# A change to a kernel

A Trainium2 kernel in raw Bass. Each change is traced through the code before it is run; then its result is given, and at the end why.

## The inputs

From the reference program:

~~~python
kernel_name = 'mk_lm_tower_d1_tok_ids1024_r4_bd6b4f'
~~~

The reference program's inputs, by name, type and shape:

~~~text
x: int32 [64, 128]
L0_tok_tw0: float32 [64, 256]
L0_tok_tw1: float32 [448, 256]
L0_tok_tw2: float32 [3584, 256]
L0_tok_tw3: float32 [46161, 256]
L0_tok_ts0: float32 [1, 256]
L0_tok_ts1: float32 [1, 256]
L0_tok_ts2: float32 [1, 256]
L0_tok_ts3: float32 [1, 256]
L0_attn_norm1_w: float32 [256]
L0_attn_in_proj_w: float32 [1064, 256]
L0_attn_conv_w: float32 [544, 1, 4]
L0_attn_conv_b: float32 [544]
L0_attn_A_param: float32 [8, 16]
L0_attn_dt_bias: float32 [8]
L0_attn_D_skip: float32 [8]
L0_attn_out_proj_w: float32 [256, 512]
L0_attn_out_proj_b: float32 [256]
L0_attn_norm2_w: float32 [256]
L0_attn_fc1_w: float32 [1024, 256]
L0_attn_fc1_b: float32 [1024]
L0_attn_fc2_w: float32 [256, 1024]
L0_attn_fc2_b: float32 [256]
L0_ffn_weight_int8: int8 [256, 256]
L0_ffn_weight_scale: float32 [256, 1]
L0_ffn_bias: float32 [256]
~~~

## The kernel

This version passes the check below. Parts that the changes do not touch are left out, as marked.

~~~python
from contextlib import ExitStack
import concourse.bass as bass
from concourse import mybir
from concourse.alu_op_type import AluOpType as ALU
ACT = mybir.ActivationFunctionType
AX = mybir.AxisListType
F32 = mybir.dt.float32
BF16 = mybir.dt.bfloat16
I32 = mybir.dt.int32
I8 = mybir.dt.int8
P = 128
SEQS, LEN, D = 64, 128, 256
# ... lines 13 to 23 left out
CH = 2
CL = LEN // CH
# ... lines 26 to 45 left out
        self.sem, self.per = sem, per
    def at(self, g, k=None):
        return g * self.per + (self.per if k is None else k)
def build(nc, a, out):
    with ExitStack() as ctx:
# ... lines 51 to 66 left out
        causal = sb("causal", [P, CH, CL])
# ... lines 68 to 103 left out
        with ExitStack() as part:
# ... lines 105 to 135 left out
            def _(sp):
# ... lines 137 to 141 left out
                for n, (src, np_, nr, _) in enumerate(tiles):
# ... lines 143 to 194 left out
            def _(dve):
# ... lines 196 to 230 left out
                for n, (_, np_, nr, tier) in enumerate(tiles):
# ... lines 232 to 297 left out
        X2 = sb("X2", [P, CL, 2, LANES])
        Gs = sb("Gs", [P, CL + 1, 2, LANES])
        stp = sb("stp", [P, 2, LANES])
        rm = sb("rm", [P, CL, LANES])
# ... lines 302 to 304 left out
        bk = sb("bk", [P, CL, LANES])
# ... lines 306 to 309 left out
        qbd = [sb(f"qbd{i}", [P, CH, 4, CL]) for i in range(2)]
        MT = [sb(f"MT{i}", [P, CH, 4, CL]) for i in range(2)]
        uT = sb("uT", [P, UT, TOK])
        utok = sb("utok", [P, G, DIN])
        sz = sb("sz", [P, UT, TOK])
        gl = [sb(f"gl{i}", [P, TOK]) for i in range(LEAD)]
        ssq = sb("ssq", [P, 6, G])
        half = sb("half", [P, G])
        eps5 = sb("eps5", [P, G])
        eps6 = sb("eps6", [P, G])
        st3 = sb("st3", [P, G, 6])
        mv3 = sb("mv3", [P, G, 2])
        mx3 = sb("mx3", [P, G])
        scan_rows = nc.dram_tensor("scan_rows", (SMALL, TOK), F32, kind="Internal").ap()
        begun = sem("begun")
        quant = signal("quant", 5 * G)
        bn = signal("bn", G)
        ln = signal("ln", 6)
        xr_ready = signal("xr_ready", G)
        xr_T = signal("xr_T", KD)
        xT_ready = signal("xT_ready", KD)
        small_mm = signal("small_mm", 1)
        tap0 = signal("tap0", 1)
        dt_in = signal("dt_in", 2)
        cv = signal("cv", TAPS - 1)
        bc_silu = signal("bc_silu", 1)
        bc_sq = signal("bc_sq", 1)
        dt_act = signal("dt_act", 2)
        ss_mm = signal("ss_mm", 1)
        nrm_act = signal("nrm_act", 2)
        nrm_dve = signal("nrm_dve", 3)
        d_ready = signal("d_ready", 1)
        bc_ready = signal("bc_ready", 1)
        d_stored = signal("d_stored", 16)
        bc_stored = signal("bc_stored", 16)
        d_in = signal("d_in", 16 * 4 * HG)
        b_in = signal("b_in", 16 * 2 * 4)
        c_in = signal("c_in", 16 * 2 * 4)
        x_ready = signal("x_ready", 4)
        bk_ready = signal("bk_ready", HG)
        rec = signal("rec", 2 * CL)
        sq_ready = signal("sq_ready", 1)
        kq = signal("kq", 11)
        inverted = signal("inverted", 1)
        k_ready = signal("k_ready", 3)
        q_ready = signal("q_ready", HG)
        u_mm = signal("u_mm", UT)
        u_tap0 = signal("u_tap0", UT)
        u_cv = signal("u_cv", UT * (TAPS - 1))
        u_ready = signal("u_ready", UT)
        z_mm = signal("z_mm", UT)
        z_ready = signal("z_ready", UT)
        u_T = signal("u_T", G)
        utok_ready = signal("utok_ready", G)
        stats_held = signal("stats_held", 2)
        xl_dve = signal("xl_dve", G)
        xl_ready = signal("xl_ready", 1)
        qbd_ready = signal("qbd_ready", 4 * HG * G)
        s_mm = signal("s_mm", HG * G)
        m_ready = signal("m_ready", HG * G)
        y_mm = signal("y_mm", HG * G)
        gate1 = signal("gate1", UT)
        yg_ready = signal("yg_ready", UT)
        o_mm = signal("o_mm", 2)
        x2_ready = signal("x2_ready", 2)
        ssq_ready = signal("ssq_ready", G)
        rsq = signal("rsq", 12)
        xm_ready = signal("xm_ready", G)
        xm_T = signal("xm_T", KD)
        xmT_ready = signal("xmT_ready", KD)
        f1_mm = signal("f1_mm", FT)
        gelu = signal("gelu", FT)
        f2_mm = signal("f2_mm", FT + 1)
        hx = signal("hx", 2)
        h2_ready = signal("h2_ready", 2)
        stats3 = signal("stats3", G)
        bn3 = signal("bn3", G)
        mu3_ready = signal("mu3_ready", 1)
        ln3 = signal("ln3", 2)
        x3 = signal("x3", G)
        mx = signal("mx", 2)
        def since(g, n=1):
# ... lines 392 to 401 stand in the diff
                lambda j: dve.tensor_scalar(v(j), v(j), tk(2, j), tk(3, j), ALU.min, ALU.max),
# ... lines 403 to 413 stand in the diff
                dve.bn_stats(st[:, j, :], rows(g, j))
            dve.drain()
            for j in range(G):
                dve.bn_aggr(mv[:, j, :], st[:, j, :]).then_inc(bn.sem, 1)
        def pool_norm_factors(pool, g):
            pool.wait_ge(bn.sem, bn.at(g))
            var = mv[:, :, 1]
            if since(g):
                pool.wait_ge(stats_held.sem, stats_held.at(g - 1))
                pool.wait_ge(xr_ready.sem, xr_ready.at(g - 1))
            pool.tensor_tensor(lnst[:, 0, :], var, eps5[:], ALU.add).then_inc(ln.sem, 1)
            pool.wait_ge(ln.sem, ln.at(g, 1))
            pool.tensor_tensor(lnst[:, 1, :], lnst[:, 0, :], half[:, 0:G], ALU.pow).then_inc(ln.sem, 1)
            pool.wait_ge(ln.sem, ln.at(g, 2))
            pool.tensor_tensor(lnst[:, 2, :], lnst[:, 1, :], lnst[:, 1, :], ALU.mult).then_inc(ln.sem, 1)
            pool.wait_ge(ln.sem, ln.at(g, 3))
            pool.tensor_tensor(lnst[:, 3, :], lnst[:, 2, :], var, ALU.mult).then_inc(ln.sem, 1)
            pool.wait_ge(ln.sem, ln.at(g, 4))
            pool.tensor_tensor(lnst[:, 3, :], lnst[:, 3, :], eps6[:], ALU.add).then_inc(ln.sem, 1)
            pool.wait_ge(ln.sem, ln.at(g, 5))
            pool.tensor_tensor(lnst[:, 4, :], lnst[:, 3, :], half[:, 0:G], ALU.pow).then_inc(ln.sem, 1)
        def dve_rms_rows(dve, g):
            if since(g):
                dve.wait_ge(xr_T.sem, xr_T.at(g - 1))
            if since(g, 3):
                dve.wait_ge(xm_T.sem, xm_T.at(g - 3))
            dve.wait_ge(ln.sem, ln.at(g))
            for j in range(G):
                dve.tensor_scalar(xr[:, j, :], rows(g, j), mv[:, j, 0:1], lnst[:, 1, j:j + 1],
                                  ALU.subtract, ALU.mult).then_inc(x3r.sem, 1)
            for j in range(G):
                dve.wait_ge(x3r.sem, x3r.at(g, j + 1))
                dve.tensor_scalar(xr[:, j, :], xr[:, j, :], lnst[:, 4, j:j + 1], None, ALU.mult) \
                    .then_inc(xr_ready.sem, 1)
        x3r = signal("xr_ln", G)
        def pe_transpose_rows(pe, g):
            pe.wait_ge(xr_ready.sem, xr_ready.at(g))
            if since(g, 2):
                pe.wait_ge(utok_ready.sem, utok_ready.at(g - 2))
            elif since(g):
                pe.wait_ge(bc_ready.sem, bc_ready.at(0))
                pe.wait_ge(d_ready.sem, d_ready.at(0))
            for k in range(KD):
                for j in range(G):
                    last = pe.transpose(tb[k][:, j * LEN:(j + 1) * LEN], xr[:, j, k * P:(k + 1) * P], ident[:])
                last.then_inc(xr_T.sem, 1)
        def act_rows_T(act, g):
            if since(g):
                act.wait_ge(z_mm.sem, z_mm.at(g - 1))
            for k in range(KD):
                act.wait_ge(xr_T.sem, xr_T.at(g, k + 1))
                act.activation(xT[:, k, :], tb[k][:, :], ACT.Copy).then_inc(xT_ready.sem, 1)
        def project(pe, dst, c0, c1, done):
            for k in range(KD):
                last = pe.matmul(dst, w_in[:, k, c0:c1], xT[:, k, :], start=(k == 0), stop=(k == KD - 1))
            last.then_inc(done, 1)
        def pe_small(pe, g):
            pe.wait_ge(xT_ready.sem, xT_ready.at(g))
            project(pe, tb[0][0:SMALL, :], 2 * DIN, 2 * DIN + SMALL, small_mm.sem)
        BC = slice(0, 2 * NST)
        DT = slice(2 * NST, SMALL)
        def act_small_in(act, g):
            ps = tb[0]
            act.wait_ge(small_mm.sem, small_mm.at(g))
            act.activation(bc[BC, :], ps[BC, :], ACT.Identity, bias=c("bc_bias", 0, BC), scale=c("bc_tap", TAPS - 1, BC)) \
                .then_inc(tap0.sem, 1)
            act.activation(bc[DT, :], ps[DT, :], ACT.Identity, bias=c("dt_bias", 0, DT)).then_inc(dt_in.sem, 1)
            act.activation(bsq[DT, :], ps[DT, :], ACT.Abs, bias=c("dt_bias", 0, DT)).then_inc(dt_in.sem, 1)
        def act_small_silu(act, g):
            act.wait_ge(cv.sem, cv.at(g))
            act.activation(bc[BC, :], bc[BC, :], ACT.Silu).then_inc(bc_silu.sem, 1)
            act.wait_ge(bc_silu.sem, bc_silu.at(g))
            act.activation(bsq[BC, :], bc[BC, :], ACT.Square).then_inc(bc_sq.sem, 1)
            act.wait_ge(dt_in.sem, dt_in.at(g))
            act.activation(bsq[DT, :], bsq[DT, :], ACT.Exp, scale=-1.0).then_inc(dt_act.sem, 1)
            act.wait_ge(dt_act.sem, dt_act.at(g, 1))
            act.activation(bsq[DT, :], bsq[DT, :], ACT.Ln, bias=1.0).then_inc(dt_act.sem, 1)
        def act_small_norm(act, g):
            act.wait_ge(ss_mm.sem, ss_mm.at(g))
            act.activation(nrm[:], tb[1][BC, :], ACT.Ln, bias=c("eps6", 0, BC)).then_inc(nrm_act.sem, 1)
# ... lines 494 to 507 left out
        def dve_d(dve, g):
            if since(g):
# ... lines 510 to 513 left out
        def dve_bc(dve, g):
            if since(g):
                dve.wait_ge(bc_stored.sem, bc_stored.at(g - 1))
            dve.wait_ge(nrm_act.sem, nrm_act.at(g))
            dve.scalar_tensor_tensor(bsq[BC, :], nrm[:], -0.5, nrm[:], ALU.mult, ALU.mult).then_inc(nrm_dve.sem, 1)
            dve.wait_ge(nrm_dve.sem, nrm_dve.at(g, 1))
            dve.scalar_tensor_tensor(bsq[BC, :], tb[1][BC, :], 1e-6, bsq[BC, :], ALU.add, ALU.mult) \
                .then_inc(nrm_dve.sem, 1)
            dve.wait_ge(nrm_dve.sem, nrm_dve.at(g, 2))
            dve.scalar_tensor_tensor(nrm[:], bsq[BC, :], 1.5, nrm[:], ALU.add, ALU.mult).then_inc(nrm_dve.sem, 1)
            dve.wait_ge(nrm_dve.sem, nrm_dve.at(g, 3))
            dve.tensor_tensor(bcd[BC, :], bc[BC, :], nrm[:], ALU.mult).then_inc(bc_ready.sem, 1)
        def sp_replicate(sp, g):
            sp.wait_ge(d_ready.sem, d_ready.at(g))
            if since(g):
# ... lines 529 to 538 left out
            if since(g):
# ... lines 540 to 543 left out
            if since(g):
# ... lines 545 to 549 left out
        def act_rep(act, g):
            if since(g):
# ... lines 552 to 558 left out
        def dve_bk(dve, g, hg):
            if hg == 0:
                if since(g):
# ... lines 562 to 567 left out
        def pool_recurrence(pool, g, steps):
            if steps[0] == 0:
                pool.wait_ge(x_ready.sem, x_ready.at(g))
                if since(g):
                    pool.wait_ge(kq.sem, kq.at(g - 1))
                    pool.wait_ge(k_ready.sem, k_ready.at(g - 1))
            for t in steps:
                if t:
                    pool.wait_ge(rec.sem, rec.at(g, 2 * t))
                pool.tensor_tensor(stp[:], Gs[:, t, ::-1, :], X2[:, t, :, :], ALU.mult).then_inc(rec.sem, 1)
                pool.wait_ge(rec.sem, rec.at(g, 2 * t + 1))
                pool.tensor_tensor(Gs[:, t + 1, :, :], Gs[:, t, :, :], stp[:], ALU.add).then_inc(rec.sem, 1)
        def act_squares(act, g):
            act.wait_ge(rec.sem, rec.at(g))
            act.wait_ge(bk_ready.sem, bk_ready.at(g))
            act.activation(X2[:, :, :, :], Gs[:, 1:, :, :], ACT.Square, scale=DOWN40).then_inc(sq_ready.sem, 1)
        def first(ap):
            return ap.rearrange("p t (s c) -> p c s t", c=CH)[:, 0]
        def second(ap):
            return ap.rearrange("p t (s c) -> p c s t", c=CH)[:, 1]
        def dve_keys(dve, g):
            dve.wait_ge(sq_ready.sem, sq_ready.at(g))
            dve.tensor_tensor(rm[:], X2[:, :, 0, :], X2[:, :, 1, :], ALU.add).then_inc(kq.sem, 1)
            if since(g):
                dve.wait_ge(s_mm.sem, s_mm.at(g - 1))
            dve.tensor_tensor(Kf[:, :, 0:CL], first(bk[:]), first(Gs[:, 0:CL, 1, :]), ALU.mult).then_inc(k_ready.sem, 1)
            dve.tensor_tensor(Kf[:, :, P + CL:2 * P], second(bk[:]), second(Gs[:, 0:CL, 1, :]), ALU.mult) \
# ... lines 595 to 597 left out
            dve.reciprocal(rm_end[:], lane0(rm[:, CL - 1, :])).then_inc(kq.sem, 1)
            dve.wait_ge(kq.sem, kq.at(g, 2))
            dve.scalar_tensor_tensor(ends[:, 0, :], lane0(Gs[:, CL, 1, :]), DOWN80, rm_end[:],
                                     ALU.mult, ALU.mult).then_inc(kq.sem, 1)
            dve.scalar_tensor_tensor(ends[:, 1, :], lane0(Gs[:, CL, 0, :]), DOWN80, rm_end[:],
                                     ALU.mult, ALU.mult).then_inc(kq.sem, 1)
            dve.wait_ge(c_in.sem, c_in.at(g))
            if since(g):
                dve.wait_ge(qbd_ready.sem, qbd_ready.at(g - 1))
            for hg in range(HG):
                dve.tensor_tensor(Qf[:, hg, :].rearrange("p (s t) -> p s t", t=CL),
                                  Gs[:, 1:, 0, hg * SC:(hg + 1) * SC].rearrange("p t s -> p s t"),
                                  c_rep[:].rearrange("p (s t) -> p s t", t=CL), ALU.mult).then_inc(kq.sem, 1)
# ... lines 611 to 618 left out
            t1 = X2[:].rearrange("p t a l -> p (t a l)")[:, 0:2 * SC * CL].rearrange("p (a s t) -> p a s t", a=2, s=SC)
            bcast = lambda i: ends[:, i, :].unsqueeze(2).to_broadcast([P, SC, CL])
            dve.tensor_tensor(t1[:, 0], first(Gs[:, 0:CL, 1, :]), bcast(2), ALU.mult).then_inc(kq.sem, 1)
            dve.tensor_tensor(t1[:, 1], first(Gs[:, 0:CL, 0, :]), bcast(3), ALU.mult).then_inc(kq.sem, 1)
# ... lines 623 to 625 left out
            dve.tensor_tensor(Kf[:, :, P:P + CL], first(bk[:]), t1[:, 0], ALU.mult).then_inc(k_ready.sem, 1)
        def dve_inverse(dve, g):
            dve.reciprocal(rm[:], rm[:]).then_inc(inverted.sem, 1)
        def dve_queries(dve, g):
            dve.wait_ge(inverted.sem, inverted.at(g))
            for hg in range(HG):
                q = Qf[:, hg, :].rearrange("p (s t) -> p s t", t=CL)
                dve.scalar_tensor_tensor(q, rm[:, :, hg * SC:(hg + 1) * SC].rearrange("p t s -> p s t"), DOWN80, q,
                                         ALU.mult, ALU.mult).then_inc(q_ready.sem, 1)
        def pe_u(pe, g):
            for f in range(UT):
                if since(g):
                    pe.wait_ge(gate1.sem, gate1.at(g - 1, f + 1))
                project(pe, pj[f][:, :], DIN + f * P, DIN + (f + 1) * P, u_mm.sem)
        def act_u_tap0(act, g):
            for f in range(UT):
                act.wait_ge(u_mm.sem, u_mm.at(g, f + 1))
                if since(g):
# ... lines 644 to 669 left out
        def act_silu_z(act, g, tiles):
            if tiles[0] == 0 and since(g):
# ... lines 672 to 686 left out
        def act_utok(act, g):
            if since(g):
# ... lines 689 to 692 left out
        def dve_hold_stats(dve, g):
            if since(g):
# ... lines 695 to 698 left out
        def dve_layer_norm(dve, g):
            dve.wait_ge(stats_held.sem, stats_held.at(g))
            if since(g):
# ... lines 702 to 710 left out
        def act_q_blocks(act, g, which):
            if which[0] == 0:
                act.wait_ge(q_ready.sem, q_ready.at(g))
                if since(g):
                    act.wait_ge(s_mm.sem, s_mm.at(g - 1))
            for i in which:
# ... lines 717 to 724 left out
        def pe_scores(pe, g, i):
# ... lines 726 to 730 left out
            elif since(g):
                pe.wait_ge(h2_ready.sem, h2_ready.at(g - 1, i + 1))
            for ch in range(CH):
                last = pe.matmul(sbk[i % 2][:, ch * 4 * CL:(ch + 1) * 4 * CL], Kf[:, hg * G + j, ch * P:(ch + 1) * P],
                                 qbd[i % 2][:, ch, :, :], start=True, stop=True)
            last.then_inc(s_mm.sem, 1)
        def dve_mask(dve, g, i):
# ... lines 738 to 740 left out
            elif since(g):
                dve.wait_ge(y_mm.sem, y_mm.at(g - 1))
            dve.tensor_tensor(MT[i % 2][:], sbk[i % 2][:, :].rearrange("p (c h t) -> p c h t", c=CH, h=4),
                              causal[:].unsqueeze(2).to_broadcast([P, CH, 4, CL]), ALU.mult).then_inc(m_ready.sem, 1)
        def pe_scan_out(pe, g, i):
            hg, j = divmod(i, G)
            pe.wait_ge(m_ready.sem, m_ready.at(g, i + 1))
            if i == 0:
                pe.wait_ge(utok_ready.sem, utok_ready.at(g))
                pe.wait_ge(z_ready.sem, z_ready.at(g))
                if since(g):
# ... lines 752 to 781 left out
        def act_sum_squares(act, g, n):
            if n == 0 and since(g):
# ... lines 784 to 824 left out
                act.activation(mT[:, k, :], sbk[k][:, :], ACT.Copy).then_inc(xmT_ready.sem, 1)
        def pe_fc1(pe, g, n, scanned):
            if n == 0:
                pe.wait_ge(xmT_ready.sem, xmT_ready.at(g))
            if n < 4:
                if scanned is not None:
                    pe.wait_ge(z_ready.sem, z_ready.at(scanned, n + 1))
            else:
                pe.wait_ge(gelu.sem, gelu.at(g, n - 3))
            for k in range(KD):
                last = pe.matmul(pj[n % 4][:, :], w_fc1[:, k, n * P:(n + 1) * P], mT[:, k, :],
                                 start=(k == 0), stop=(k == KD - 1))
            last.then_inc(f1_mm.sem, 1)
        def act_gelu(act, g, n):
            act.wait_ge(f1_mm.sem, f1_mm.at(g, n + 1))
            if n >= LEAD:
                act.wait_ge(f2_mm.sem, f2_mm.at(g, n - LEAD + 1))
            elif since(g):
                act.wait_ge(f2_mm.sem, f2_mm.at(g - 1))
            act.activation(gl[n % LEAD][:], pj[n % 4][:, :], ACT.Gelu_apprx_tanh, bias=c("fc1_bias", n)) \
                .then_inc(gelu.sem, 1)
        def pe_fc2(pe, g, n):
            if n == 0:
                pe.wait_ge(x2_ready.sem, x2_ready.at(g))
            pe.wait_ge(gelu.sem, gelu.at(g, n + 1))
            for j in range(G):
                last = pe.matmul(sbk[j // 2][:, (j % 2) * D:(j % 2 + 1) * D], gl[n % LEAD][:, j * LEN:(j + 1) * LEN],
                                 w_fc2[:, n, :], start=(n == 0 and j % 2 == 0), stop=(n == FT - 1),
                                 skip_group_check=True)
                if n == FT - 1 and j == 1:
                    last.then_inc(f2_mm.sem, 1)
            last.then_inc(f2_mm.sem, 1)
        def pool_residual(pool, g):
            pool.wait_ge(x2_ready.sem, x2_ready.at(g))
            pool.tensor_tensor(rows(g, 0, G), rows(g, 0, G), xl[:].rearrange("p j c -> p (j c)"), ALU.add) \
                .then_inc(hx.sem, 1)
            pool.drain()
            pool.tensor_tensor(rows(g, 0, G).rearrange("p (j c) -> p j c", j=G),
                               rows(g, 0, G).rearrange("p (j c) -> p j c", j=G),
                               fc2_b[:].unsqueeze(1).to_broadcast([P, G, D]), ALU.add).then_inc(hx.sem, 1)
        def dve_h2(dve, g):
            dve.wait_ge(hx.sem, hx.at(g))
            for n in range(2):
                dve.wait_ge(f2_mm.sem, f2_mm.at(g, FT + n))
                dve.tensor_tensor(rows(g, 2 * n, 2), sbk[n][:, :], rows(g, 2 * n, 2), ALU.add) \
                    .then_inc(h2_ready.sem, 1)
        def dve_stats3(dve, g, j):
            if j == 0:
                dve.drain()
            dve.bn_stats(st3[:, j, :], rows(g, j)).then_inc(stats3.sem, 1)
        def dve_mean3(dve, g):
            dve.drain()
            for j in range(G):
                dve.bn_aggr(mv3[:, j, :], st3[:, j, :]).then_inc(bn3.sem, 1)
            dve.wait_ge(bn3.sem, bn3.at(g))
            dve.tensor_copy(mu3[:, bass.ds(g * G, G)], mv3[:, :, 0]).then_inc(mu3_ready.sem, 1)
        def pool_rstd3(pool, g):
            pool.wait_ge(bn3.sem, bn3.at(g))
            if since(g):
                pool.wait_ge(ln3.sem, ln3.at(g - 1))
            pool.tensor_tensor(lnst[:, 5, :], mv3[:, :, 1], eps5[:], ALU.add).then_inc(ln3.sem, 1)
            pool.wait_ge(ln3.sem, ln3.at(g, 1))
            pool.tensor_tensor(rs3[:, bass.ds(g * G, G)], lnst[:, 5, :], half[:, 0:G], ALU.pow).then_inc(ln3.sem, 1)
        def dve_max3(dve, g, staged):
            dve.wait_ge(q_ready.sem, q_ready.at(staged))
            dve.wait_ge(ln3.sem, ln3.at(g))
            dve.wait_ge(mu3_ready.sem, mu3_ready.at(g))
            tmp3 = rm[:].rearrange("p t l -> p (t l)").rearrange("p (j c) -> p j c", j=G)
            for j in range(G):
                dve.tensor_scalar(tmp3[:, j, :], rows(g, j), mu3[:, bass.ds(g * G + j, 1)],
                                  rs3[:, bass.ds(g * G + j, 1)], ALU.subtract, ALU.mult).then_inc(x3.sem, 1)
            dve.wait_ge(x3.sem, x3.at(g))
            dve.tensor_reduce(mx3[:], tmp3, AX.X, ALU.max, apply_absolute_value=True).then_inc(mx.sem, 1)
            dve.wait_ge(mx.sem, mx.at(g, 1))
            dve.tensor_tensor(gmax[:], gmax[:], mx3[:], ALU.max).then_inc(mx.sem, 1)
        def turns(eng, turn):
            turn(0, True, False, False, True)
            turn(1, True, True, False, True)
            with eng.Fori(2, GROUPS - 1) as g:
                turn(g, True, True, True, True)
# ... lines 905 to 910 stand in the diff
                for f in range(UT):
                    if first and f == 2:
                        pe_transpose_rows(pe, g)
                    if second:
                        pe_z(pe, p, f)
                if third:
                    pe_mlp_T(pe, m)
                if first:
                    pe_small(pe, g)
                for n in range(FT + LEAD):
                    if third and n < FT:
                        pe_fc1(pe, m, n, p if second else None)
                    if second and n == FT + 1:
                        pe_u_T(pe, p, g if first else None, 0)
                        pe_u_T(pe, p, g if first else None, 1)
                    if third and n >= LEAD:
                        pe_fc2(pe, m, n - LEAD)
                    if first and n == 4:
                        pe_ss(pe, g)
                if second:
                    pe_u_T(pe, p, g if first else None, 2)
                    pe_u_T(pe, p, g if first else None, 3)
                    for i in range(HG * G):
                        pe_scores(pe, p, i)
                        if i:
                            pe_scan_out(pe, p, i - 1)
                    pe_scan_out(pe, p, HG * G - 1)
                if first:
                    pe_u(pe, g)
                if second:
                    pe_out(pe, p)
            turns(pe, turn)
        def act_turn(act):
            def turn(g, first, second, third, nxt):
                p, m = g - 1, g - 2
                if second:
                    act_silu_z(act, p, (0, 1))
                if third:
                    act_rms_rows(act, m, g if first else None)
                if second:
                    act_silu_z(act, p, (2,))
                if first:
                    act_rows_T(act, g)
                if second:
# ... lines 955 to 966 stand in the diff
                    if first and n == 3:
                        act_small_norm(act, g)
                    if first and n == 6:
                        act_rep(act, g)
                if second:
                    act_q_blocks(act, p, range(2))
                    act_utok(act, p)
                    act_q_blocks(act, p, range(2, HG * G))
                if first:
                    act_u_tap0(act, g)
                if first:
                    act_silu_u(act, g, (0, 1))
                if second:
                    act_sum_squares(act, p, 0)
                if first:
                    act_silu_u(act, g, (2,))
                if second:
                    act_sum_squares(act, p, 1)
                if first:
                    act_silu_u(act, g, (3,))
            turns(act, turn)
        def dve_turn(dve):
# ... lines 989 to 995 stand in the diff
                    dve_keys(dve, p)
                if first:
                    dve_d(dve, g)
                if second:
# ... lines 1000 to 1020 stand in the diff
                        dve_mean3(dve, m)
                if second:
                    dve_gate(dve, p)
                if first:
                    dve_conv_u(dve, g, (0, 1))
                if nxt:
                    dve_rms_rows(dve, g + 1)
                if second:
                    dve_x2(dve, p, 0)
                if first:
                    dve_conv_u(dve, g, (2,))
                if second:
                    dve_x2(dve, p, 1)
                if first:
                    dve_conv_u(dve, g, (3,))
                if second:
                    dve_rms(dve, p)
                if third:
                    dve_max3(dve, m, p if second else GROUPS - 1)
            dve_quantise(dve, 0)
            dve_row_stats(dve, 0)
            dve_rms_rows(dve, 0)
            turns(dve, turn)
        def pool_turn(pool):
            def turn(g, first, second, third, nxt):
                p, m = g - 1, g - 2
                if third:
# ... lines 1048 to 1057 stand in the diff
                    pool_recurrence(pool, g, range(CL // 2, CL))
            pool_norm_factors(pool, 0)
            turns(pool, turn)
        with nc.Block() as block:
            @block.sync
            def _(sp):
                def turn(g, first, second, third, nxt):
                    if first:
                        sp_replicate(sp, g)
                turns(sp, turn)
            @block.tensor
            def _(pe):
                pe_turn(pe)
            @block.scalar
            def _(act):
                act_turn(act)
            @block.vector
            def _(dve):
                dve.tensor_copy(Gs[:, 0, 0, :], c("part0").to_broadcast([P, LANES]))
                dve.tensor_copy(Gs[:, 0, 1, :], c("part1").to_broadcast([P, LANES]))
                dve.memset(Kf[:], 0.0)
                dve.memset(qbd[0][:], 0.0)
                dve.memset(qbd[1][:], 0.0)
                dve.memset(eps5[:], 1e-5)
                dve.memset(eps6[:], 1e-6)
                dve.memset(half[:], -0.5).then_inc(begun, 1)
                dve_turn(dve)
            @block.gpsimd
            def _(pool):
                pool.wait_ge(begun, 1)
                pool_turn(pool)
        stage.close()
        with ExitStack() as part:
            def tmp(name, shape, dt=F32):
                return part.enter_context(nc.sbuf_tensor(name, shape, dt))
            f32q = [tmp(f"f32q{i}", [P, G, D]) for i in range(2)]
            whole = [tmp(f"whole{i}", [P, G, D], BF16) for i in range(2)]
            wholeT = [tmp(f"wholeT{i}", [P, KD, TOK], BF16) for i in range(2)]
            accT = [tmp(f"accT{i}", [P, KD, TOK]) for i in range(2)]
            res = [tmp(f"res{i}", [P, G, D]) for i in range(2)]
            rs_q = tmp("rs_q", [P, SEQS])
            xmax = tmp("xmax", [P, 8])
            q_cols = tmp("q_cols", [P, 2, KD])
            shift = tmp("shift", [P, 2])
            q_cols_in = sem("q_cols_in")
            gm_max, gm_T, xs_step = sem("gm_max"), sem("gm_T"), sem("xs_step")
            rq = signal("rq", G)
            rounded = signal("rounded", 2)
            whole_ready = signal("whole_ready", 1)
            whole_T = signal("whole_T", 1)
            wT_ready = signal("wT_ready", 1)
            acc_mm = signal("acc_mm", KD)
            accT_ready = signal("accT_ready", KD)
            out_T = signal("out_T", 2)
            res_ready = signal("res_ready", 2)
            stored = [signal(f"stored{i}", 16) for i in range(2)]
            out_v = out.rearrange("b t c -> t b c")
            block = part.enter_context(nc.Block())
            def twice(eng, body):
                body(0, 0, 0)
                body(1, 1, 0)
                with eng.Fori(1, GROUPS // 2) as i:
                    body(i * 2, 0, i)
                    body(i * 2 + 1, 1, i)
            def later(i):
                return not isinstance(i, int) or i > 0
            @block.sync
            def _(sp):
                def store(g, b, i):
                    sp.wait_ge(res_ready.sem, res_ready.at(g))
                    sp.dma_start(out_v[:, bass.ds(g * G, G), :], res[b][:]).then_inc(stored[b].sem, 16)
                sp.dma_start(q_cols[:], a["q_cols"]).then_inc(q_cols_in, 16)
                twice(sp, store)
                for b in range(2):
                    sp.wait_ge(stored[b].sem, stored[b].at(GROUPS // 2 - 1))
            @block.tensor
            def _(pe):
                pe.wait_ge(gm_max, 1)
                pe.transpose(bank[0][0:1, 0:P], xmax[:, 0:1], ident[:]).then_inc(gm_T, 1)
                pe.wait_ge(gm_max, 2)
# ... lines 1138 to 1254 left out
def kernel(x, L0_tok_tw0, L0_tok_tw1, L0_tok_tw2, L0_tok_tw3, L0_tok_ts0, L0_tok_ts1, L0_tok_ts2, L0_tok_ts3,
# ... lines 1256 to 1292 left out
    s, t = np.arange(P)[:, None, None], np.arange(LEN).reshape(1, CH, CL)
# ... lines 1294 to 1321 left out
~~~

## The check

Each version is built for the chip and then run in the instruction-level simulator with its race detector on. The run must end, and the outputs must be finite and agree with the reference within bounds. A version can fail by a data race, a semaphore race, a deadlock, NaN or inf, wrong values, a read of memory that it has not written, or a refusal by the build. The simulator fills memory that was never written with NaN and refuses most reads of bytes that still belong to an earlier tile.

## Change 1, to the kernel above

~~~diff
--- before.py
+++ after.py
@@ -392,10 +392,10 @@
             return not isinstance(g, int) or g >= n
         def chunks(ap):
             return ap.rearrange("p (s t) -> p t s", t=CL)
-        def dve_quantise(dve, g):
+        def dve_quantise(dve, g, which=range(5)):
             tk = lambda i, j: tok[:, i, bass.ds(g * G + j, 1)]
             v = lambda j: MT[j // 2][:].rearrange("p c h t -> p (c h t)")[:, (j % 2) * D:(j % 2 + 1) * D]
-            if since(g, 3):
+            if which[0] == 0 and since(g, 3):
                 dve.wait_ge(y_mm.sem, y_mm.at(g - 3))
             steps = (
                 lambda j: dve.tensor_scalar(v(j), rows(g, j), tk(0, j), MAGIC, ALU.mult, ALU.add),
@@ -403,11 +403,11 @@
                 lambda j: dve.tensor_scalar(v(j), v(j), MAGIC, tk(1, j), ALU.subtract, ALU.mult),
                 lambda j: dve.tensor_tensor(v(j), v(j), rows(g, j), ALU.subtract),
                 lambda j: dve.scalar_tensor_tensor(rows(g, j), v(j), tk(4, j), rows(g, j), ALU.mult, ALU.add))
-            for n, step in enumerate(steps):
+            for n in which:
                 for j in range(G):
                     if n and j % 2 == 0:
                         dve.wait_ge(quant.sem, quant.at(g, (n - 1) * G + j + 2))
-                    step(j).then_inc(quant.sem, 1)
+                    steps[n](j).then_inc(quant.sem, 1)
         def dve_row_stats(dve, g):
             dve.drain()
             for j in range(G):
@@ -905,6 +905,7 @@
             turn(GROUPS - 1, True, True, True, False)
             turn(GROUPS, False, True, True, False)
             turn(GROUPS + 1, False, False, True, False)
+        QA, RS, SQ = 3, 2, 0
         def pe_turn(pe):
             def turn(g, first, second, third, nxt):
                 p, m = g - 1, g - 2
@@ -955,12 +956,14 @@
                     act_silu_z(act, p, (3,))
                 if third:
                     act_mlp_T(act, m)
+                if second and SQ < 0:
+                    act_squares(act, p)
                 if first:
                     act_small_in(act, g)
                 for n in range(FT):
                     if third:
                         act_gelu(act, m, n)
-                    if second and n == 0:
+                    if second and n == SQ:
                         act_squares(act, p)
                     if first and n == 1:
                         act_small_silu(act, g)
@@ -989,7 +992,7 @@
             def turn(g, first, second, third, nxt):
                 p, m = g - 1, g - 2
                 if nxt:
-                    dve_quantise(dve, g + 1)
+                    dve_quantise(dve, g + 1, range(0, QA))
                 if first:
                     dve_conv_small(dve, g)
                 if second:
@@ -1000,21 +1003,25 @@
                     dve_layer_norm(dve, p)
                 if first:
                     dve_hold_stats(dve, g)
+                if second:
+                    dve_inverse(dve, p)
+                if first:
+                    dve_bc(dve, g)
+                if second:
+                    dve_queries(dve, p)
                 if nxt:
-                    dve_row_stats(dve, g + 1)
-                if second:
-                    dve_inverse(dve, p)
-                if first:
-                    dve_bc(dve, g)
-                if second:
-                    dve_queries(dve, p)
+                    dve_quantise(dve, g + 1, range(QA, 5))
                 if third:
                     dve_h2(dve, m)
+                if second and nxt:
+                    dve.wait_ge(quant.sem, quant.at(g + 1))
                 for i in range(HG * G):
                     if second:
                         dve_mask(dve, p, i)
                     if third and i < G:
                         dve_stats3(dve, m, i)
+                    if nxt and i == RS:
+                        dve_row_stats(dve, g + 1)
                     if first and i in (G, G + 1):
                         dve_bk(dve, g, i - G)
                     if third and i == G + 2:
@@ -1048,10 +1055,10 @@
                     pool_residual(pool, m)
                 if second:
                     pool_out_bias(pool, p)
+                if first:
+                    pool_recurrence(pool, g, range(0, CL // 2))
                 if nxt:
                     pool_norm_factors(pool, g + 1)
-                if first:
-                    pool_recurrence(pool, g, range(0, CL // 2))
                 if third:
                     pool_rstd3(pool, m)
                 if first:
~~~

### Trace

1. Hunks in order.
 - `dve_quantise` gains `which`; only the slice starting at 0 keeps the `y_mm` wait; steps go through `steps[n]`. Touches `MT[0..1]`, rows(g+1), `quant`.
 - `QA, RS, SQ = 3, 2, 0` are defined.
 - ACT: a `SQ < 0` branch, and `n == SQ` in place of `n == 0`.
 - DVE turn: quantise runs as 0..2 at the head.
 - DVE turn: steps 3..4 follow `dve_queries`; a `quant` wait follows `dve_h2`; `dve_row_stats` moves into the mask loop at i == 2. Touches `MT`, `st`, `mv`, `bn`.
 - Pool: the first half of `pool_recurrence` now precedes `pool_norm_factors(g + 1)`. Touches `lnst`, `Gs`, `stp`, `ln`, `rec`.

2. Quantise counts. `quant` has per = 5*G, and G = 4 follows from four slots in two MT buffers, so per = 20. For group g+1 the base is 20(g+1). Steps 0, 1, 2 give 12 increments; steps 3, 4 give 8. The second slice at n = 3, j = 0 waits for base + 2*4 + 0 + 2 = 10, and j = 2 waits for 12; both come from the first slice, earlier on this queue. n = 4 waits for 14 and 16, met by step 3. The call for group 0 uses `range(5)` and all five steps. The total per group stays 20, so the counts agree and no increment is lost.

3. Does skipping the `y_mm` wait in the second slice expose MT? The first slice for group g+1 in turn g waits `y_mm.at(g - 2)`, the group scanned in the previous turn. At g = 0 and 1, `since` is false for groups 1 and 2, and no scan ran before turn 1. At g = 2 the wait is for group 0; at g = GROUPS-2 it is for group GROUPS-4. The next scan's MT writer is `dve_mask(p, 0)` in this same turn, later on the DVE queue. So the wait from the first slice still covers the second.

4. MT must now survive from step 2 to step 3. Between them come `dve_conv_small`, `dve_keys`, `dve_d`, `dve_layer_norm`, `dve_hold_stats`, `dve_inverse`, `dve_bc` and `dve_queries`. The printed ones use `rm`, `Kf`, `Qf`, `ends`, `X2`, `bsq`, `nrm`, `bcd`; none names MT. Bodies of conv_small, d, layer_norm and hold_stats, and parts of keys, are left out, so their scratch cannot be read. The printed lines show no writer of MT there.

5. Could `dve_mask(p, 0)` overwrite MT[0] while step 4 still reads it? The Trainium skill's Vector engine page says the drain between operations is not a visibility fence, but shows this for a read after a write; for this overwrite I look for a wait or an explicit drain as well. Formerly the drain in `dve_row_stats` stood in between. Now `if second and nxt: dve.wait_ge(quant.sem, quant.at(g + 1))` waits for 20(g+2): at g = 1, 60, reached only when all of step 4 for group 2 is complete. For g = 0 no mask runs; for g >= GROUPS-1 no quantise runs. Every combination is covered.

6. Row statistics read rows(g+1), which step 4 writes. `dve_row_stats` begins with `dve.drain()`, also in turn 0 where the new wait is skipped. The loop `for i in range(HG * G)` is unconditional, so i == 2 is reached in turn 0; rows(g+1) has no other printed writer in this interval. The `bn_stats` to `bn_aggr` order has its second drain. `st` and `st3` are separate buffers, so interleaving with `dve_stats3` at i = 0..3 shares nothing. Stats3's opening drain at j = 0 still follows h2.

7. `mv` is overwritten later than before. `dve_hold_stats(g)` is still earlier on DVE, and the opening drain of row_stats finishes it. Pool's reads of `mv` for group g ended before `ln` reached its value, and `dve_rms_rows(g)` waited for that in the previous turn. Closed by `dve.wait_ge(ln.sem, ln.at(g))`.

8. Pool's `lnst`. `pool_norm_factors(g + 1)` still waits `bn.at(g+1)`, `stats_held.at(g)`, `xr_ready.at(g)`. Each internal dependency keeps its `ln` wait. Recurrence uses `stp`, `Gs`, `X2`, disjoint from `lnst`. At the seam, the second half starts at t = CL//2 = 32 with `rec.at(g, 64)`, met by step 31, so inserting norm_factors between halves breaks nothing.

9. Is there a cycle now? `dve_rms_rows(g+1)` needs `ln(g+1)`, which sits behind Pool steps 0..31. Those need `x_ready(g)`, `kq(g-1)`, `k_ready(g-1)`. The last two come from `dve_keys(p)`, near the head of the DVE turn. `act_rep` for x sits at n = 6 in the ACT loop and follows replication on SP, which needs `d_ready`. `dve_d` and `dve_bc` precede the mask loop. ACT's `act_small_norm` at n = 3 needs `ss_mm`, issued by PE at n = 4. None requires `bn(g+1)` or DVE work past `dve_rms_rows`. Parts of `act_rep` and `sp_replicate` are left out, but those bodies are unchanged.

10. The other direction: `bn(g+1)` now waits behind masks 0..2. These need `s_mm(p)`, hence `qbd_ready` from ACT after its gelu loop, hence `q_ready(p)`, already issued by DVE before. They also need `f2_mm(m)` and `hx(m)` through `dve_h2`; `pool_residual` is first in Pool's turn, ahead of recurrence. Scan output needs `z_ready`, `utok_ready`. None waits for `ln(g+1)`. `pool_rstd3(m)` then waits `bn3`, issued at i = 6, which does not need Pool. The graph has no printed cycle.

11. ACT: `SQ < 0` is false and `n == SQ` is n == 0, so its order is unchanged. `dve_inverse`, `dve_bc`, `dve_queries` keep their mutual order; `inverted` and `q_ready` still precede their waiters.

12. Weighing: the riskiest access is the mask write into MT over quantised scratch, closed by the added `quant.at(g + 1)` wait. The row-stats read is closed by its drain, and the Pool move finds no cycle. The residual doubt is an omitted body using MT in step 4's gap. The forecast is a pass.

Verdict before the run: it passes the check (chance of passing: 90 in 100).

### Result

The version passed the check.

## Why change 1 passed

A near version failed with a data race:

~~~text
RaceCondition: Single-core race (core 0)
WRITE(MT0) without proper synchronization with prior op READ(MT0) which is DVE instruction #299, but this WRITE is only synchronized with DVE instructions through #298.
Prior Instruction I-3123 : DVE TensorScalarPtr wait:S[quant]>=54 out=[dt.float32@h_set+2048:[[16384, 128], [1, 256]]] in=[dt.float32@MT0_set:[[512, 128], [1, 256]], dt.float32@tok_set+264:[[320, 128], [1, 1]], dt.float32@h_set+2048:[[16384, 128], [1, 256]]] op0=AluOpType.mult reverse0=False op1=AluOpType.add reverse1=False apply_transpose=False is_tensor_scalar_addr=False is_scalar_tensor_tensor=True is_tensor_tensor_scan=False negate_second_output=False  update:S[quant]++1
[cut]
~~~

From that version to this one:

~~~diff
--- before.py
+++ after.py
@@ -906,5 +906,5 @@
             turn(GROUPS, False, True, True, False)
             turn(GROUPS + 1, False, False, True, False)
-        QA, RS, SQ = 2, 1, -1
+        QA, RS, SQ = 3, 2, 0
         def pe_turn(pe):
             def turn(g, first, second, third, nxt):
@@ -1014,4 +1014,6 @@
                 if third:
                     dve_h2(dve, m)
+                if second and nxt:
+                    dve.wait_ge(quant.sem, quant.at(g + 1))
                 for i in range(HG * G):
                     if second:
~~~

The riskiest place is turn 1, where `dve_mask(p, 0)` writes `MT[0]` shortly after the fifth quantise step of group 2 reads it. Before the change, `dve_row_stats` opened with `dve.drain()` between them; now it runs at `i == RS`, after the first masks. `dve.wait_ge(quant.sem, quant.at(g + 1))` replaces that ordering.

The near version lacks that wait. It also sets `QA, RS, SQ = 2, 1, -1`, but with `RS` at 1 or 2 the drain still comes after mask 0, so the added wait is the line that closes this race. Its message names the reader by `wait:S[quant]>=54`: with per 20 and G 4, group 2 has base 40, and n = 4, j = 0 waits for 40 + 14. It reads `MT0` and adds to `h_set+2048`, which is 2·4·256. The last wait in that step, at j = 2, is for 56, and covers only up to the end of the fourth step. So #298 is likely that step's last instruction and #299 the first read of the fifth. The write is not named by line; it is likely mask 0, the next printed writer of `MT[0]`.

With the wait, at g = 1 the mask needs quant 60, reached only when all 20 operations of group 2 are done. The message shows that issue order on DVE alone did not satisfy the checker; the kernel before the change, with a drain in between, passed.

On a chip. No chip run of this version is shown, and a pass in the simulator leaves that open.

The trace in hindsight. The forecast was right. Step 5 decided it: it names the moved drain and the wait to 60 that replaces it.

Step 10 has a false phrase: bn3 is said to be one "which does not need Pool". DVE reaches i = 6 only after `dve_h2`, which waits `hx`, incremented by Pool. Step 10 had said so itself, and `pool_residual` comes earlier in Pool's turn, so no cycle follows.

Steps 4, 9 and 10 rested partly on left-out bodies (`dve_conv_small`, `dve_layer_norm`, `act_rep`, `sp_replicate`, `act_utok`). The pass settles for the simulator that none of them disturbs MT in the gap or closes a cycle.

To carry over. When a block that opens with a drain moves later on a DVE queue, list the buffers read or written before its old place and accessed again before its new one, where at least one of the two is a write, and check that a wait or an explicit drain now covers each.
